# A change to a kernel

A Trainium2 kernel in Tile for eight cores. Each change is traced through the code before it is run; then its result is given, and at the end why.

## The inputs

From the reference program:

~~~python
kernel_name = 'mk_conv_preact_d2_conv_nhwc128_61e03d'
~~~

The reference program's inputs, by name, type and shape, before any split over the cores:

~~~text
x: bfloat16 [32, 56, 56, 128]
L0_conv_rpb_table: bfloat16 [169, 4]
L0_conv_w_qkv: bfloat16 [384, 128]
L0_conv_w_proj: bfloat16 [128, 128]
L0_conv_b_proj: bfloat16 [128]
L1_conv_w0: bfloat16 [128, 128, 32]
L1_conv_w1: bfloat16 [128, 128, 32]
L1_conv_W1: bfloat16 [128, 512]
L1_conv_b1: bfloat16 [512]
L1_conv_W2: bfloat16 [512, 128]
L1_conv_b2: bfloat16 [128]
~~~

## The kernel

This version passes the check below.

~~~python
import numpy as np
import ml_dtypes
from concourse import bass, mybir, libnrt
from concourse.libnrt import PhysicalAddress
BF = mybir.dt.bfloat16
F32 = mybir.dt.float32
ET = mybir.EngineType
ACT = mybir.ActivationFunctionType
ALU = mybir.AluOpType
AX = mybir.AxisListType
NIMG = 4
NM = 32
GROUPS = [list(range(8))]
def input_shard_spec():
    return {"x": (("core_a", "core_b", "hbm"), None, None, None)}
def _consts():
    bf = ml_dtypes.bfloat16
    parts = {}
    parts["ident"] = np.eye(128, dtype=np.float32)
    j2 = np.zeros((128, 128), np.float32)
    for j in range(49):
        j2[48 - j, j] = 1.0
        j2[48 - j, 64 + j] = 1.0
    parts["flip"] = j2
    n = np.arange(56)
    D = np.sqrt(2.0 / 56) * np.cos(np.pi * (2 * n[:, None] + 1) * np.arange(NM)[None, :] / 112.0)
    D[:, 0] = np.sqrt(1.0 / 56)
    R = D[(n + 3) % 56]
    fh = np.zeros((128, 64), np.float32)
    for a in range(2):
        fh[a * 56:(a + 1) * 56, a * NM:(a + 1) * NM] = R
    parts["fwd"] = fh
    valid = np.zeros((128, 1), np.float32)
    valid[0:49] = valid[64:113] = 1.0
    parts["valid"] = np.repeat(valid, 16, 1)
    reg = np.array([1, 1, 1, 1, 2, 2, 2])
    ii, jj = np.meshgrid(np.arange(7), np.arange(7), indexing="ij")
    ii, jj = ii.reshape(-1), jj.reshape(-1)
    def m(bottom, right):
        r = (reg[ii] if bottom else 0 * ii) * 10 + (reg[jj] if right else 0 * jj)
        return (r[:, None] == r[None, :]).astype(np.float32)
    mask = np.zeros((128, 2, 4, 49), np.float32)
    for v in range(2):
        for p in range(4):
            mask[0:49, v, p] = m(False, v == 1)
            mask[64:113, v, p] = m(p == 3, v == 1)
    parts["mask"] = mask.reshape(128, -1)
    ch = np.zeros((4, NM, 4, 56), np.float32)
    for a in range(4):
        ch[a, :, a, :] = R.T
    parts["invh"] = ch.reshape(128, 224)
    cw = np.zeros((4, NM, 7, 4, 2, 4), np.float32)
    for b in range(7):
        for j in range(4):
            for half in range(2):
                for r in range(4):
                    cw[r, :, b, j, half, r] = R[half * 28 + 4 * b + j]
    parts["invw"] = cw.reshape(128, 7 * 32)
    where, off = {}, 0
    for k, v in parts.items():
        where[k] = (off, v.shape[1])
        off += v.shape[1]
    table = np.concatenate(list(parts.values()), 1).astype(bf)
    g = np.kron(np.eye(32), np.ones((4, 4))) / (4.0 * 3136.0)
    return table, where, g.astype(np.float32)
def _rolled(x, j0=0, j1=28):
    lead = (slice(None),) * (len(x.shape) - 3)
    for p0, r0, nr in ((0, 3, 53), (53, 0, 3)):
        for half, lo, hi, w0 in ((0, 0, 28, 3), (1, 0, 25, 31), (1, 25, 28, -25)):
            lo, hi = max(lo, j0), min(hi, j1)
            if lo < hi:
                yield slice(half * 56 + p0, half * 56 + p0 + nr), slice(lo, hi), x[lead + (slice(r0, r0 + nr), slice(w0 + lo, w0 + hi), slice(None))]
def kernel(tc, ins, outs):
    nc = tc.nc
    x, out = ins["x"], outs[0]
    land = [nc.dram_tensor(f"land{i}", [8, 112, 28 * 128], BF) for i in range(NIMG)]
    scr = [nc.dram_tensor(f"scr{i}", [2, 56, 28, 128], BF) for i in range(NIMG)]
    table, where, gmat = _consts()
    ctab = nc.inline_tensor(table, name="c_table")
    cgind = nc.inline_tensor(gmat, name="c_gind")
    consts = tc.sbuf_pool(name="consts", bufs=1)
    keep = consts.__enter__()
    pool1 = tc.sbuf_pool(name="p1", bufs=1)
    sb = pool1.__enter__()
    psum1 = tc.psum_pool(name="ps1", bufs=1)
    ps = psum1.__enter__()
    xs = [keep.tile([112, 28, 128], BF, name=f"x_{i}") for i in range(NIMG)]
    def load_x(i, engines):
        for k, (p_, t_, src) in enumerate(_rolled(x[i])):
            engines[k % len(engines)].dma_start(out=xs[i][p_, t_, :], in_=src)
    load_x(0, [nc.sync, nc.scalar])
    ones = keep.tile([112, 1], BF, name="ones")
    nc.vector.memset(ones[:], 1.0)
    mhalf = keep.tile([128, 1], F32, name="mhalf")
    nc.vector.memset(mhalf[:], -0.5)
    tbl = keep.tile([128, table.shape[1]], BF, name="tbl")
    cut = where["valid"][0] + 16
    nc.scalar.dma_start(out=tbl[:, 0:cut], in_=ctab[:, 0:cut])
    wraw = sb.tile([128, 3, 128], BF, name="wraw")
    nc.sync.dma_start(out=wraw[:], in_=ins["L0_conv_w_qkv"][:].rearrange("(t d) c -> d t c", t=3))
    gind = keep.tile([128, 128], F32, name="gind")
    nc.scalar.dma_start(out=gind[:], in_=cgind[:])
    wpraw = sb.tile([128, 128], BF, name="wpraw")
    nc.sync.dma_start(out=wpraw[:], in_=ins["L0_conv_w_proj"][:])
    tab = keep.tile([49, 7, 28], BF, name="tab")
    for a in range(7):
        src = bass.AP(tensor=ins["L0_conv_rpb_table"], offset=a * 13 * 4, ap=[[4, 7], [52, 7], [1, 28]])
        (nc.sync if a % 2 else nc.scalar).dma_start(out=tab[a * 7:(a + 1) * 7, :, :], in_=src)
    nc.sync.dma_start(out=tbl[:, cut:], in_=ctab[:, cut:])
    def part(name):
        o, n = where[name]
        return tbl[:, o:o + n]
    ident, flip, valid = part("ident"), part("flip"), part("valid")
    fwd, invh, invw = part("fwd")[0:112], part("invh"), part("invw")
    mask = part("mask").rearrange("p (v q i) -> p v q i", v=2, q=4)
    load_x(1, [nc.sync])
    brow = keep.tile([112, 2, 128], BF, name="brow")
    for k, key in enumerate(("L0_conv_b_proj", "L1_conv_b2")):
        nc.sync.dma_start(out=brow[:, k, :], in_=bass.AP(tensor=ins[key], offset=0, ap=[[0, 112], [1, 128]]))
    colr = keep.tile([128, 5], BF, name="colr")
    nc.sync.dma_start(out=colr[:, 0:4], in_=ins["L1_conv_b1"][:].rearrange("(k p) -> p k", p=128))
    nc.sync.dma_start(out=colr[:, 4:5], in_=ins["L0_conv_b_proj"][:].rearrange("(p k) -> p k", k=1))
    w1 = keep.tile([128, 512], BF, name="w1")
    nc.sync.dma_start(out=w1[:], in_=ins["L1_conv_W1"][:])
    w2 = keep.tile([128, 4, 128], BF, name="w2")
    nc.sync.dma_start(out=w2[:], in_=ins["L1_conv_W2"][:].rearrange("(k p) o -> p k o", p=128))
    wm = [keep.tile([128, NM, 128], BF, name=f"wm{k}") for k in range(2)]
    rall = keep.tile([128, NIMG * 8 * 16], F32, name="rall")
    cols = keep.tile([128, 5], F32, name="cols")
    b1 = cols[:, 0:4]
    bsum = keep.tile([112, 128], F32, name="bsum")
    crow = [keep.tile([112, 128], F32, name=f"crow{i}") for i in range(NIMG)]
    ccol = [keep.tile([128, 2], F32, name=f"ccol{i}") for i in range(NIMG)]
    def fourier_tiles(pool, k):
        d = {"x1w": pool.tile([112, 28, 128], BF, name=f"x1w{k}")}
        d["F"] = [pool.tile([128, NM, 56], BF, name=f"F{k}{a}") for a in range(2)]
        d["YT"] = pool.tile([128, 2, 56, NM], BF, name=f"YT{k}")
        d["Y"] = pool.tile([128, 2, 14, 128], BF, name=f"Y{k}")
        return d
    sets = [fourier_tiles(keep, 0)]
    mraw = keep.tile([128, 128, NM], BF, name="mraw")
    NV, NP = 4, 2
    vts = [sb.tile([128, 4, 4, 33], BF, name=f"vt{k}") for k in range(NV)]
    p2s = [sb.tile([128, 16, 128], BF, name=f"pbd{k}") for k in range(NP)]
    xTs = [sb.tile([128, 64, 64], BF, name=f"xT{k}") for k in range(2)]
    kTs = [sb.tile([128, 4 * 392 + 16], BF, name=f"kT{k}") for k in range(3)]
    qms = [sb.tile([128, 4, 4 * 392], BF, name=f"qm{k}") for k in range(2)]
    nc.vector.memset(xTs[0][:, :, 49:64], 0.0)
    for k in range(2):
        nc.gpsimd.memset(qms[k][:].rearrange("p h t -> p (h t)").bitcast(F32), 0.0)
    for k in range(3):
        nc.gpsimd.memset(kTs[k][:, 1568:1584], 0.0)
    for k in range(NP):
        nc.gpsimd.memset(p2s[k][:].rearrange("p g t -> p (g t)").bitcast(F32), 0.0)
        nc.gpsimd.memset(p2s[k][0:64, :, 49:64], 1.0)
        nc.gpsimd.memset(p2s[k][64:128, :, 113:128], 1.0)
    nc.gpsimd.memset(xTs[1][:, :, 49:64], 0.0)
    def gram(gp, xt, j0, j1):
        for j in range(j0, j1):
            nc.tensor.matmul(gp[:, 0:128], lhsT=xt[:, j, :], rhs=xt[:, j, :], start=(j == 0), stop=(j == 27), skip_group_check=True)
            nc.tensor.matmul(gp[:, 128:129], lhsT=xt[:, j, :], rhs=ones[:], start=False, stop=(j == 27), skip_group_check=True)
    class Stats:
        def __init__(self, pool, ps, bufs, shift=None):
            self.pool, self.ps, self.bufs, self.shift = pool, ps, bufs, shift
        def start(self):
            self.gp = self.ps.tile([128, 130], F32, name="g", tag="m", bufs=self.bufs)
        def sums(self):
            pool, gp = self.pool, self.gp
            junk = pool.tile([128, 128], F32, name="junk", bufs=1)
            st = pool.tile([128, 2], F32, name="st", bufs=2)
            nc.vector.tensor_tensor(junk[:], gp[:, 0:128], ident, ALU.mult)
            nc.vector.tensor_copy(st[:, 1:2], gp[:, 128:129])
            nc.vector.tensor_reduce(st[:, 0:1], junk[:], AX.X, ALU.add)
            if self.shift is not None:
                c, nc_ = self.shift
                u = pool.tile([128, 1], F32, name="shu", bufs=2)
                nc.vector.scalar_tensor_tensor(u[:], in0=st[:, 1:2], scalar=2.0, in1=nc_, op0=ALU.mult, op1=ALU.add)
                nc.vector.tensor_tensor(st[:, 1:2], st[:, 1:2], nc_, ALU.add)
                nc.vector.scalar_tensor_tensor(st[:, 0:1], in0=u[:], scalar=c, in1=st[:, 0:1], op0=ALU.mult, op1=ALU.add)
            self.st = st
        def average(self):
            self.mp = self.ps.tile([128, 2], F32, name="mp", tag="m", bufs=self.bufs)
            nc.tensor.matmul(self.mp[:], lhsT=gind[:], rhs=self.st[:], start=True, stop=True)
        def root(self):
            pool = self.pool
            mv = pool.tile([128, 2], F32, name="mv", bufs=2)
            r = pool.tile([128, 1], F32, name="r", bufs=2)
            var = pool.tile([128, 1], F32, name="var", bufs=2)
            nc.vector.tensor_copy(mv[:], self.mp[:])
            nc.vector.tensor_tensor(var[:], mv[:, 1:2], mv[:, 1:2], ALU.mult)
            nc.vector.tensor_tensor(var[:], mv[:, 0:1], var[:], ALU.subtract)
            nc.vector.tensor_scalar(var[:], var[:], 0.0, 1e-5, ALU.max, ALU.add)
            nc.gpsimd.tensor_tensor(r[:], var[:], mhalf[:], ALU.pow)
            self.r, self.mv = r, mv
    wT = sb.tile([128, 384], BF, name="wT")
    wpT = sb.tile([128, 128], BF, name="wpT")
    ebt = sb.tile([128, 2, 4, 4, 49], BF, name="ebt")
    img = [dict() for _ in range(NIMG)]
    fimg = [dict() for _ in range(NIMG)]
    def setup_weights():
        tp = ps.tile([128, 512], BF, name="wtp", tag="m", bufs=4)
        for t in range(3):
            nc.tensor.transpose(tp[:, t * 128:(t + 1) * 128], wraw[:, t, :], ident)
        nc.tensor.transpose(tp[:, 384:512], wpraw[:], ident)
        nc.vector.tensor_copy(wT[:], tp[:, 0:384])
        nc.vector.tensor_copy(wpT[:], tp[:, 384:512])
    def setup_bias():
        bp = ps.tile([128, 196], F32, name="bp", tag="m", bufs=4)
        nc.tensor.matmul(bp[:], lhsT=flip[0:49], rhs=tab[:].rearrange("p a b -> p (a b)"), start=True, stop=True)
        eb = sb.tile([128, 4, 49], BF, name="eb")
        nc.scalar.activation(eb[:], bp[:].rearrange("p (i h) -> p h i", h=4), ACT.Exp)
        for v in range(2):
            for p in range(4):
                nc.vector.tensor_tensor(ebt[:, v, p], eb[:], mask[:, v, p].unsqueeze(1).broadcast_to([128, 4, 49]), ALU.mult)
        for k in range(NV):
            nc.vector.tensor_copy(vts[k][:].rearrange("p q h e -> p (q h) e")[:, :, 32], valid)
    def gram_part(i, j0, j1):
        d = img[i]
        if j0 == 0:
            d["stats"] = Stats(sb, ps, 4)
            d["stats"].start()
        gram(d["stats"].gp, xs[i], j0, j1)
    def weights_a(i):
        d = img[i]
        d["stats"].root()
    def weights_b(i):
        d = img[i]
        r, mv = d["stats"].r, d["stats"].mv
        ws = sb.tile([128, 384], BF, name="ws", bufs=2)
        nmu = sb.tile([128, 1], BF, name="nmu", bufs=2)
        nc.vector.tensor_scalar(nmu[:], mv[:, 1:2], -1.0, None, ALU.mult)
        nc.vector.tensor_scalar(ws[:, 0:128], wT[:, 0:128], r[:], 32.0 ** -0.5, ALU.mult, ALU.mult)
        nc.vector.tensor_scalar(ws[:, 128:384], wT[:, 128:384], r[:], None, ALU.mult)
        d["ws"], d["nmu"] = ws, nmu
    def weights_c(i):
        d = img[i]
        ws, nmu = d["ws"], d["nmu"]
        bq = ps.tile([128, 2], F32, name="bq", tag="m", bufs=4)
        nc.tensor.matmul(bq[:, 0:1], lhsT=ws[:, 0:128], rhs=nmu[:], start=True, stop=True)
        nc.tensor.matmul(bq[:, 1:2], lhsT=ws[:, 256:384], rhs=nmu[:], start=True, stop=True)
        bqv = sb.tile([128, 1], F32, name="bqv", bufs=2)
        nc.vector.tensor_copy(bqv[:], bq[:, 0:1])
        vb = sb.tile([128, 112], BF, name="vb", bufs=2)
        nc.vector.tensor_copy(vb[:], bq[:, 1:2].broadcast_to([128, 112]))
        d["bq"], d["vb"] = bqv, vb
    def constants(i):
        vb = img[i]["vb"]
        cp = ps.tile([128, 129], F32, name="cp", tag="m", bufs=4)
        nc.tensor.matmul(cp[0:112, 0:128], lhsT=vb[:], rhs=wpT[:], start=True, stop=True, skip_group_check=True)
        nc.tensor.matmul(cp[:, 128:129], lhsT=wpT[:], rhs=vb[:, 0:1], start=True, stop=True, skip_group_check=True)
        nc.vector.tensor_tensor(crow[i][:], cp[0:112, 0:128], bsum[:], ALU.add)
        nc.vector.tensor_tensor(ccol[i][:, 0:1], cp[:, 128:129], cols[:, 4:5], ALU.add)
        nc.vector.tensor_scalar(ccol[i][:, 1:2], ccol[i][:, 0:1], 3136.0, None, ALU.mult)
    def xT_part(i, q):
        tp = ps.tile([128, 7, 2, 56], BF, name="xtp", tag="m", bufs=4)
        for j in range(7):
            nc.tensor.transpose(tp[:, j].rearrange("p a b -> p (a b)"), xs[i][:, q * 7 + j, :], ident[0:112, 0:112])
        xT = xTs[i % 2]
        for a in range(2):
            s = 2 * q + a
            dst = xT[:, s * 8:s * 8 + 8, 0:49].rearrange("p w (i j) -> p w i j", j=7)
            src = tp[:, :, a].rearrange("p j (w i) -> p w i j", i=7)
            if a:
                nc.vector.tensor_copy(dst, src)
            else:
                nc.scalar.copy(dst, src)
    def qk(i, s, direct=False):
        d = img[i]
        hf = 2 * i + s // 4
        if s % 4 == 0 and not direct:
            d["qT"] = sb.tile([128, 1568], BF, name="qT", bufs=2)
        kT, qm, ws = kTs[hf % 3], qms[hf % 2], d["ws"]
        c0 = (s % 4) * 392
        rhs = xTs[i % 2][:, s * 8:s * 8 + 8, 0:49]
        qp = ps.tile([128, 392], F32, name="qp", tag="m", bufs=4)
        nc.tensor.matmul(qp[:], lhsT=ws[:, 0:128], rhs=rhs, start=True, stop=True)
        if direct:
            for h in range(4):
                b = slice(32 * h, 32 * h + 32)
                if h < 2:
                    nc.scalar.activation(qm[b, h, c0:c0 + 392], qp[b], ACT.Identity, bias=d["bq"][b])
                else:
                    nc.vector.tensor_scalar(qm[b, h, c0:c0 + 392], qp[b], d["bq"][b], None, ALU.add)
        else:
            nc.scalar.activation(d["qT"][:, c0:c0 + 392], qp[:], ACT.Identity, bias=d["bq"][:])
        kp = ps.tile([128, 392], F32, name="kp", tag="m", bufs=4)
        nc.tensor.matmul(kp[:], lhsT=ws[:, 128:256], rhs=rhs, start=True, stop=True)
        nc.vector.tensor_copy(kT[:, c0:c0 + 392], kp[:])
        if s % 4 == 3 and not direct:
            for h in range(4):
                nc.sync.dma_start(out=qm[32 * h:32 * h + 32, h, :], in_=d["qT"][32 * h:32 * h + 32, :])
    def vee(u):
        i, s = divmod(u, 8)
        vt = vts[u % NV]
        vp = ps.tile([128, 4, 128], F32, name="vp", tag="m", bufs=4)
        for p in range(4):
            w = s * 8 + 2 * p
            nc.tensor.matmul(vp[:, p, :], lhsT=xTs[i % 2][:, w:w + 2, :].rearrange("c w t -> c (w t)"), rhs=img[i]["ws"][:, 256:384], start=True, stop=True)
        nc.scalar.copy(vt[:].rearrange("p q h e -> p (q h) e")[:, :, 0:32], vp[:].rearrange("p q (h e) -> p (q h) e", e=32))
    st = {}
    def scores(u):
        i, s = divmod(u, 8)
        hf = u // 4
        sp = ps.tile([128, 2, 512], F32, name="sp", tag="s", bufs=1)
        for p in range(4):
            for ab in range(2):
                c = ((s % 4) * 8 + 2 * p + ab) * 49
                nc.tensor.matmul(sp[64 * ab:64 * ab + 64, p // 2, (p % 2) * 196:(p % 2) * 196 + 196],
                                 lhsT=kTs[hf % 3][:, c:c + 64], rhs=qms[hf % 2][:, :, c:c + 49], start=True, stop=True)
        pe = sb.tile([128, 16, 49], BF, name="pe", bufs=2)
        nc.scalar.activation(pe[:].rearrange("p (b g) t -> p b (g t)", b=2), sp[:, :, 0:392], ACT.Exp)
        st["pe", u] = pe
    def mult(u):
        pe = st.pop(("pe", u))
        ebv = ebt[:, 1 if u % 8 == 7 else 0].rearrange("p q h t -> p (q h) t")
        p2 = p2s[u % NP]
        nc.gpsimd.tensor_tensor(p2[0:64, :, 0:49], pe[0:64], ebv[0:64], ALU.mult)
        nc.vector.tensor_tensor(p2[64:128, :, 64:113], pe[64:128], ebv[64:128], ALU.mult)
    def attend(u):
        p2, vt = p2s[u % NP], vts[u % NV]
        op = ps.tile([128, 2, 512], F32, name="op", tag="o", bufs=1)
        for p in range(4):
            for h in range(4):
                c = (p % 2) * 132 + h * 33
                nc.tensor.matmul(op[:, p // 2, c:c + 33], lhsT=p2[:, p * 4 + h, :], rhs=vt[:, p, h, :], start=True, stop=True)
        ov = op[:, :, 0:264].rearrange("p b (g e) -> p b g e", e=33)
        rr = rall[:, u * 16:u * 16 + 16].rearrange("p (b g) -> p b g", b=2)
        nc.vector.reciprocal(rr, ov[:, :, :, 32])
        ob = sb.tile([128, 2, 8, 32], BF, name="ob", bufs=2)
        nc.vector.tensor_tensor(ob[:], ov[:, :, :, 0:32], rr.unsqueeze(3).broadcast_to([128, 2, 8, 32]), ALU.mult)
        st["ob", u] = ob
    def oT_part(u):
        i, s = divmod(u, 8)
        d = img[i]
        if s == 0:
            d["oT"] = sb.tile([128, 28, 2, 56], BF, name="oT", bufs=2)
        ob = st.pop(("ob", u))
        tp = ps.tile([128, 4, 128], BF, name="otp", tag="m", bufs=4)
        for p in range(4):
            nc.tensor.transpose(tp[:, p, :], ob[:].rearrange("p b g e -> p (b g e)")[:, p * 128:(p + 1) * 128], ident)
        src = tp[:].rearrange("c p (a t) -> c (p a) t", a=2)[:, :, 0:49].rearrange("c w (i j) -> c j w i", j=7)
        q = s // 2
        dst = d["oT"][:, 7 * q:7 * q + 7, s % 2, :].rearrange("c j (w i) -> c j w i", i=7)
        nc.scalar.copy(dst, src)
    def proj(i, b):
        d = img[i]
        pp = ps.tile([112, 4, 128], F32, name="pp", tag="m", bufs=4)
        for j in range(4):
            nc.tensor.matmul(pp[:, j, :], lhsT=d["oT"][:, 4 * b + j].rearrange("c a h -> c (a h)"), rhs=wpT[:], start=True, stop=True)
        nc.vector.tensor_tensor(xs[i][:, 4 * b:4 * b + 4, :], pp[:], xs[i][:, 4 * b:4 * b + 4, :], ALU.add)
        if b == 6:
            nc.sync.dma_start(out=scr[i][:].rearrange("a h j c -> (a h) (j c)"), in_=xs[i][:].rearrange("p j c -> p (j c)"))
    def load_w(i):
        d = fimg[i]
        d.update(sets[i % 2])
        for a in range(2):
            for half in range(2):
                p0 = a * 56 + half * 28
                nc.sync.dma_start(out=d["x1w"][p0:p0 + 28, :, :], in_=scr[i][half, a::2].rearrange("n j c -> j n c"))
        d["src"] = (d["x1w"], xs[i])
    def dct(ps, bufs, i, a, b):
        n = 8 if b < 3 else 4
        d = fimg[i]
        F, src = d["F"][a], d["src"][a]
        fp = ps.tile([128, 16, NM], F32, name="fp", tag="m", bufs=bufs)
        for k in range(n):
            nc.tensor.matmul(fp[:, 2 * k:2 * k + 2, :].rearrange("c a m -> c (a m)"), lhsT=src[:, 8 * b + k, :], rhs=fwd, start=True, stop=True)
        dst = F[:, :, 16 * b:16 * b + 2 * n].rearrange("c m t -> c t m")
        if b % 2:
            nc.vector.tensor_scalar(dst, fp[:, 0:2 * n, :], d["stats"].r[:], None, ALU.mult)
        else:
            nc.scalar.activation(dst, fp[:, 0:2 * n, :], ACT.Identity, scale=d["stats"].r[:])
        if b == 3:
            nc.vector.tensor_scalar(F[:, 0, :], F[:, 0, :], d["dc"][:], None, ALU.add)
    def mix(ps, bufs, i, a, b):
        d = fimg[i]
        mp = ps.tile([128, 8, 56], F32, name="mix", tag="m", bufs=bufs)
        for k in range(8):
            nc.tensor.matmul(mp[:, k, :], lhsT=wm[a][:, 8 * b + k, :], rhs=d["F"][a][:, 8 * b + k, :], start=True, stop=True)
        dst = d["YT"][:, a, :, 8 * b:8 * b + 8].rearrange("o t m -> o m t")
        if b % 2:
            nc.vector.tensor_copy(dst, mp[:])
        else:
            nc.scalar.copy(dst, mp[:])
    def flipY(ps, bufs, i, a, b):
        d = fimg[i]
        tp = ps.tile([128, 7, 128], BF, name="ytp", tag="m", bufs=bufs)
        yf = d["YT"][:, a].rearrange("o t m -> o (t m)")
        for k in range(7):
            g = 7 * b + k
            nc.tensor.transpose(tp[:, k, :], yf[:, g * 128:(g + 1) * 128], ident)
        if b % 2:
            nc.vector.tensor_copy(d["Y"][:, a, 7 * b:7 * b + 7, :], tp[:])
        else:
            nc.scalar.copy(d["Y"][:, a, 7 * b:7 * b + 7, :], tp[:])
    def dc(pool, i):
        d = fimg[i]
        r, mv = d["stats"].r, d["stats"].mv
        d["dc"] = pool.tile([128, 1], F32, name="dc", bufs=2)
        nc.vector.tensor_tensor(d["dc"][:], ccol[i][:, 0:1], mv[:, 1:2], ALU.subtract)
        nc.vector.tensor_scalar(d["dc"][:], d["dc"][:], r[:], 56.0 ** 0.5, ALU.mult, ALU.mult)
    def prologue(pool, ps, bufs, i):
        d = fimg[i]
        d["stats"] = S = Stats(pool, ps, bufs, (ccol[i][:, 0:1], ccol[i][:, 1:2]))
        def first():
            S.start()
            gram(S.gp, xs[i], 0, 14)
        yield first
        yield lambda: gram(S.gp, xs[i], 14, 28)
        yield S.sums
        yield S.average
        yield S.root
        yield lambda: dc(pool, i)
        for a in (1, 0):
            for b in range(4):
                yield lambda a=a, b=b: dct(ps, bufs, i, a, b)
        yield lambda: nc.gpsimd.tensor_tensor(xs[i][:], xs[i][:], crow[i][:].unsqueeze(1).broadcast_to([112, 28, 128]), ALU.add)
        for a in (1, 0):
            for b in range(4):
                yield lambda a=a, b=b: mix(ps, bufs, i, a, b)
        for a in (1, 0):
            for b in range(2):
                yield lambda a=a, b=b: flipY(ps, bufs, i, a, b)
    eng = {ET.PE, ET.Activation, ET.DVE, ET.Pool}
    NU = NIMG * 8
    PROJ = {5: (0,), 7: (1,), 8: (2,), 9: (3,), 10: (4,), 11: (5, 6)}
    with tc.manual_schedule(engines=eng):
        gram_part(0, 0, 28)
        setup_weights()
        img[0]["stats"].sums()
        xT_part(0, 0)
        img[0]["stats"].average()
        weights_a(0)
        xT_part(0, 1)
        weights_b(0)
        setup_bias()
        weights_c(0)
        for s in range(4):
            qk(0, s, direct=True)
        xT_part(0, 2)
        xT_part(0, 3)
        vee(0)
        scores(0)
        load_x(2, [nc.sync])
        qk(0, 4)
        late = []
        for t in range(NU + 4):
            i, k = divmod(t, 8)
            nx = i + 1
            if 0 <= t - 2 < NU:
                attend(t - 2)
            if 0 <= t - 1 < NU:
                mult(t - 1)
            if t + 1 < NU:
                vee(t + 1)
            if t == 0:
                gram_part(1, 0, 28)
            if nx < NIMG:
                if k == 0:
                    img[nx]["stats"].sums()
                if k == 1:
                    img[nx]["stats"].average()
                    weights_a(nx)
                if k == 2:
                    weights_b(nx)
                    xT_part(nx, 0)
                if k == 3:
                    weights_c(nx)
                if 3 <= k < 6:
                    xT_part(nx, k - 2)
            if t == 2:
                constants(0)
            if nx < NIMG and k == 6:
                constants(nx)
            if t > 0 and t + 5 < NU + 1 and t + 4 < NU:
                qk(*divmod(t + 4, 8))
            if nx + 1 < NIMG and k >= 4:
                gram_part(nx + 1, 7 * (k - 4), 7 * (k - 3))
            for pi in (i - 1, i):
                if 0 <= pi < NIMG:
                    for b in PROJ.get(t - 8 * pi, ()):
                        proj(pi, b)
            if 0 <= t - 3 < NU:
                oT_part(t - 3)
            if 0 < t < NU:
                scores(t)
            for _ in range((len(late) + NU + 3 - t) // (NU + 4 - t)):
                late.pop(0)()
            if t == 0:
                nc.vector.tensor_copy(cols[:], colr[:])
                nc.vector.tensor_tensor(bsum[:], brow[:, 0, :], brow[:, 1, :], ALU.add)
            if t == 3:
                load_x(3, [nc.sync])
            if t in (4, 13):
                nc.sync.dma_start(out=mraw[:], in_=ins[f"L1_conv_w{t // 13}"][:])
            if t in range(6, 12) or t in range(15, 21):
                w, o = (0, t - 6) if t < 14 else (1, t - 15)
                o0, o1 = o * 128 // 6 // 2 * 2, (o + 1) * 128 // 6 // 2 * 2
                nc.gpsimd.tensor_copy(wm[w][:, :, o0:o1], mraw[:, o0:o1, :].rearrange("i o m -> i m o"))
            if t == 21:
                load_w(0)
            if t == 25:
                late = list(prologue(sb, ps, 4, 0))
    psum1.__exit__(None, None, None)
    pool1.__exit__(None, None, None)
    CUTS = [(28,)] * (NIMG - 1) + [(8, 16, 24, 28)]
    with (
        tc.sbuf_pool(name="p2", bufs=1) as sb,
        tc.psum_pool(name="ps2", bufs=1) as ps,
        tc.collective(replica_groups=GROUPS, shared_outs=[t[:] for t in land], sems=sum(len(c) for c in CUTS)) as cc,
    ):
        sets.append(fourier_tiles(sb, 1))
        sem = list(cc.sems)
        def idct(i, b):
            Y = fimg[i]["Y"]
            ip = ps.tile([128, 448], F32, name="ip", tag="i", bufs=1)
            for g in range(2):
                nc.tensor.matmul(ip[:, g * 224:(g + 1) * 224], lhsT=Y[:, 1, 2 * b + g, :], rhs=invh, start=(g == 0), stop=False, skip_group_check=True)
            for g in range(14):
                o_ = ip[:].rearrange("o (j a h) -> o j a h", j=4, a=2)[:, :, :, 4 * g:4 * g + 4]
                nc.tensor.matmul(o_, lhsT=Y[:, 0, g, :], rhs=invw[:, 32 * b:32 * b + 32].rearrange("p (j a h) -> p j a h", j=4, a=2),
                                 start=False, stop=(g == 13), skip_group_check=True)
            hT = sb.tile([128, 448], BF, name="hT", bufs=2)
            nc.scalar.copy(hT[:], ip[:])
            fimg[i]["hT", b] = hT
        def ffn1(i, b):
            hT = fimg[i].pop(("hT", b))
            h1 = sb.tile([128, 4, 448], BF, name="h1", bufs=2)
            for k in range(4):
                fp = ps.tile([128, 448], F32, name="f1", tag="f", bufs=3)
                nc.tensor.matmul(fp[:], lhsT=w1[:, k * 128:(k + 1) * 128], rhs=hT[:], start=True, stop=True)
                if k % 2 == 0:
                    nc.scalar.activation(h1[:, k, :], fp[:], ACT.Relu, bias=b1[:, k:k + 1])
                else:
                    nc.vector.tensor_scalar(h1[:, k, :], fp[:], b1[:, k:k + 1], 0.0, ALU.add, ALU.max)
            fimg[i]["h1", b] = h1
        def ffn2(i, b):
            h1 = fimg[i].pop(("h1", b))
            if b == 0:
                fimg[i]["ot"] = sb.tile([112, 28, 128], BF, name="ot", bufs=2)
            op = ps.tile([112, 4, 128], F32, name="f2", tag="f2", bufs=1)
            for j in range(4):
                for k in range(4):
                    nc.tensor.matmul(op[:, j, :], lhsT=h1[:, k, j * 112:(j + 1) * 112], rhs=w2[:, k, :], start=(k == 0), stop=(k == 3), skip_group_check=True)
            nc.vector.tensor_tensor(fimg[i]["ot"][:, 4 * b:4 * b + 4, :], op[:], xs[i][:, 4 * b:4 * b + 4, :], ALU.add)
        with tc.manual_schedule(engines={ET.PE, ET.Activation, ET.DVE}):
            idct(0, 0)
            for i in range(NIMG):
                fill = []
                if i + 1 < NIMG:
                    load_w(i + 1)
                    fill = list(prologue(sb, ps, 3, i + 1))
                n = len(fill)
                j0 = 0
                for b in range(7):
                    part_ = fill[n * b // 7:n * (b + 1) // 7]
                    m = len(part_)
                    ffn1(i, b)
                    for f in part_[:m // 2]:
                        f()
                    if b + 1 < 7:
                        idct(i, b + 1)
                    elif i + 1 < NIMG:
                        pass
                    for f in part_[m // 2:]:
                        f()
                    ffn2(i, b)
                    if 4 * b + 4 in CUTS[i]:
                        if b == 6 and i + 1 < NIMG:
                            idct(i + 1, 0)
                        _gather(tc, cc, i, sem.pop(0), fimg[i]["ot"], land[i], out, j0, 4 * b + 4)
                        j0 = 4 * b + 4
    consts.__exit__(None, None, None)
def _gather(tc, cc, i, sem, ot, land, out, j0, j1):
    nc = tc.nc
    for arm in tc.SwitchCoreId([ET.Pool]):
        rank = arm.logical % 8
        root = arm.logical - rank
        phys = lambda l: libnrt.logical_to_physical_core_id(l, arm.node_id_4, trn_type="TRN2")
        dphys = phys(root)
        dpa = PhysicalAddress.from_phys(dphys, node_id=arm.node_id_4)
        if rank:
            mask = libnrt.get_dma_mask_from_physical(arm.pa.phys % 128, dphys % 128)
            dst = land[rank].rearrange("p (j c) -> p j c", c=128)[:, j0:j1, :]
            cc.remote_dma(dst, ot[:, j0:j1, :], remote_sem=sem, pid=dpa.pnc, routing_id=dpa.rid, dma_engine_mask=mask)
        else:
            total = sum(bin(libnrt.get_dma_mask_from_physical(phys(root + r) % 128, dphys % 128)).count("1") for r in range(1, 8))
            cc.wait_entry_barrier(synchronizes=[land[:]])
            cc.wait_inc(sem, total, acquire=[land[:]])
    lv = land[:].rearrange("r p (j c) -> r p j c", c=128)
    for arm in tc.SwitchCoreId([ET.SP]):
        if arm.logical % 8 == 0:
            for ps, ts, dst in _rolled(out[i], j0, j1):
                nc.sync.dma_start(out=dst, in_=ot[ps, ts, :])
            for ps, ts, dst in _rolled(out[4 + i::4], j0, j1):
                nc.sync.dma_start(out=dst, in_=lv[1:, ps, ts, :])
~~~

## The check

Each version is built for the chip and then run in the instruction-level simulator with its race detector on. The run must end, and the outputs must be finite and agree with the reference within bounds. A version can fail by a data race, a semaphore race, a deadlock, NaN or inf, wrong values, a read of memory that it has not written, or a refusal by the build. The simulator fills memory that was never written with NaN and refuses most reads of bytes that still belong to an earlier tile. Tile gives a tile its slot at its first write; tiles of one tag take their slots in the order in which the code first writes them, while other ready work may be reordered; a deadlock over slots is found when the kernel is built. The race detector takes semaphore waits and drains, with what follows from them, as order. Queue order serves between TensorE's matmuls and transposes, except in the row-tile case below; on another engine it does not order a compute instruction's write after an earlier compute instruction's read, whatever the distance. It also counts as data races, when nothing orders them, two engines on one PSUM bank and 32-partition quadrant, reads included; two matmuls from different row tiles of one tiling mode into one bank and quadrant; and two Pool instructions in which different Q7 cores both read or both write the same 16 partitions, the cores being counted from each operand's start partition. A wait on an engine's compute instruction covers its earlier compute instructions. Most reads of SBUF or PSUM bytes last written under another tensor's name are refused, padding included.

## Change 1, to the kernel above

~~~diff
--- before.py
+++ after.py
@@ -150,6 +150,7 @@
         nc.gpsimd.memset(qms[k][:].rearrange("p h t -> p (h t)").bitcast(F32), 0.0)
     for k in range(3):
         nc.gpsimd.memset(kTs[k][:, 1568:1584], 0.0)
+    nc.gpsimd.memset(kTs[0][:, 392:408], 0.0)
     for k in range(NP):
         nc.gpsimd.memset(p2s[k][:].rearrange("p g t -> p (g t)").bitcast(F32), 0.0)
         nc.gpsimd.memset(p2s[k][0:64, :, 49:64], 1.0)
@@ -178,9 +179,11 @@
                 nc.vector.tensor_tensor(st[:, 1:2], st[:, 1:2], nc_, ALU.add)
                 nc.vector.scalar_tensor_tensor(st[:, 0:1], in0=u[:], scalar=c, in1=st[:, 0:1], op0=ALU.mult, op1=ALU.add)
             self.st = st
+            busy(dve=600)
         def average(self):
             self.mp = self.ps.tile([128, 2], F32, name="mp", tag="m", bufs=self.bufs)
             nc.tensor.matmul(self.mp[:], lhsT=gind[:], rhs=self.st[:], start=True, stop=True)
+            busy(dve=400)
         def root(self):
             pool = self.pool
             mv = pool.tile([128, 2], F32, name="mv", bufs=2)
@@ -192,6 +195,33 @@
             nc.vector.tensor_scalar(var[:], var[:], 0.0, 1e-5, ALU.max, ALU.add)
             nc.gpsimd.tensor_tensor(r[:], var[:], mhalf[:], ALU.pow)
             self.r, self.mv = r, mv
+    load = {"act": 0, "dve": 0}
+    def slot():
+        m = max(load.values())
+        for k in load:
+            load[k] = max(load[k], m - 700) - m
+    def busy(act=0, dve=0):
+        load["act"] += act
+        load["dve"] += dve
+    def evac(dst, src, bias=None, scale=None, relu=False, cost=(0, 0)):
+        if load["act"] + cost[0] <= load["dve"] + cost[1]:
+            load["act"] += cost[0]
+            if bias is None and scale is None:
+                nc.scalar.copy(dst, src)
+            elif scale is not None:
+                nc.scalar.activation(dst, src, ACT.Identity, scale=scale)
+            else:
+                nc.scalar.activation(dst, src, ACT.Relu if relu else ACT.Identity, bias=bias)
+        else:
+            load["dve"] += cost[1]
+            if bias is None and scale is None:
+                nc.vector.tensor_copy(dst, src)
+            elif scale is not None:
+                nc.vector.tensor_scalar(dst, src, scale, None, ALU.mult)
+            elif relu:
+                nc.vector.tensor_scalar(dst, src, bias, 0.0, ALU.add, ALU.max)
+            else:
+                nc.vector.tensor_scalar(dst, src, bias, None, ALU.add)
     wT = sb.tile([128, 384], BF, name="wT")
     wpT = sb.tile([128, 128], BF, name="wpT")
     ebt = sb.tile([128, 2, 4, 4, 49], BF, name="ebt")
@@ -202,18 +232,18 @@
         for t in range(3):
             nc.tensor.transpose(tp[:, t * 128:(t + 1) * 128], wraw[:, t, :], ident)
         nc.tensor.transpose(tp[:, 384:512], wpraw[:], ident)
-        nc.vector.tensor_copy(wT[:], tp[:, 0:384])
-        nc.vector.tensor_copy(wpT[:], tp[:, 384:512])
+        nc.scalar.copy(wT[:], tp[:, 0:384])
+        nc.scalar.copy(wpT[:], tp[:, 384:512])
     def setup_bias():
         bp = ps.tile([128, 196], F32, name="bp", tag="m", bufs=4)
         nc.tensor.matmul(bp[:], lhsT=flip[0:49], rhs=tab[:].rearrange("p a b -> p (a b)"), start=True, stop=True)
-        eb = sb.tile([128, 4, 49], BF, name="eb")
         nc.scalar.activation(eb[:], bp[:].rearrange("p (i h) -> p h i", h=4), ACT.Exp)
-        for v in range(2):
-            for p in range(4):
-                nc.vector.tensor_tensor(ebt[:, v, p], eb[:], mask[:, v, p].unsqueeze(1).broadcast_to([128, 4, 49]), ALU.mult)
         for k in range(NV):
-            nc.vector.tensor_copy(vts[k][:].rearrange("p q h e -> p (q h) e")[:, :, 32], valid)
+            nc.gpsimd.tensor_copy(vts[k][:].rearrange("p q h e -> p (q h) e")[:, :, 32], valid)
+    eb = sb.tile([128, 4, 49], BF, name="eb")
+    def setup_mask(v):
+        for p in range(4):
+            nc.vector.tensor_tensor(ebt[:, v, p], eb[:], mask[:, v, p].unsqueeze(1).broadcast_to([128, 4, 49]), ALU.mult)
     def gram_part(i, j0, j1):
         d = img[i]
         if j0 == 0:
@@ -260,10 +290,7 @@
             s = 2 * q + a
             dst = xT[:, s * 8:s * 8 + 8, 0:49].rearrange("p w (i j) -> p w i j", j=7)
             src = tp[:, :, a].rearrange("p j (w i) -> p w i j", i=7)
-            if a:
-                nc.vector.tensor_copy(dst, src)
-            else:
-                nc.scalar.copy(dst, src)
+            evac(dst, src, cost=(378, 473))
     def qk(i, s, direct=False):
         d = img[i]
         hf = 2 * i + s // 4
@@ -274,21 +301,24 @@
         rhs = xTs[i % 2][:, s * 8:s * 8 + 8, 0:49]
         qp = ps.tile([128, 392], F32, name="qp", tag="m", bufs=4)
         nc.tensor.matmul(qp[:], lhsT=ws[:, 0:128], rhs=rhs, start=True, stop=True)
-        if direct:
-            for h in range(4):
-                b = slice(32 * h, 32 * h + 32)
-                if h < 2:
-                    nc.scalar.activation(qm[b, h, c0:c0 + 392], qp[b], ACT.Identity, bias=d["bq"][b])
-                else:
-                    nc.vector.tensor_scalar(qm[b, h, c0:c0 + 392], qp[b], d["bq"][b], None, ALU.add)
-        else:
-            nc.scalar.activation(d["qT"][:, c0:c0 + 392], qp[:], ACT.Identity, bias=d["bq"][:])
+        if not direct:
+            evac(d["qT"][:, c0:c0 + 392], qp[:], bias=d["bq"][:], cost=(471, 533))
         kp = ps.tile([128, 392], F32, name="kp", tag="m", bufs=4)
         nc.tensor.matmul(kp[:], lhsT=ws[:, 128:256], rhs=rhs, start=True, stop=True)
-        nc.vector.tensor_copy(kT[:, c0:c0 + 392], kp[:])
+        if not direct:
+            evac(kT[:, c0:c0 + 392], kp[:], cost=(378, 473))
+        else:
+            d["direct"] = (kT, qm, c0, qp, kp)
         if s % 4 == 3 and not direct:
             for h in range(4):
                 nc.sync.dma_start(out=qm[32 * h:32 * h + 32, h, :], in_=d["qT"][32 * h:32 * h + 32, :])
+    def qk_evac():
+        d = img[0]
+        kT, qm, c0, qp, kp = d.pop("direct")
+        for h in range(4):
+            b = slice(32 * h, 32 * h + 32)
+            evac(qm[b, h, c0:c0 + 392], qp[b], bias=d["bq"][b], cost=(471, 533))
+        evac(kT[:, c0:c0 + 392], kp[:], cost=(378, 473))
     def vee(u):
         i, s = divmod(u, 8)
         vt = vts[u % NV]
@@ -296,7 +326,7 @@
         for p in range(4):
             w = s * 8 + 2 * p
             nc.tensor.matmul(vp[:, p, :], lhsT=xTs[i % 2][:, w:w + 2, :].rearrange("c w t -> c (w t)"), rhs=img[i]["ws"][:, 256:384], start=True, stop=True)
-        nc.scalar.copy(vt[:].rearrange("p q h e -> p (q h) e")[:, :, 0:32], vp[:].rearrange("p q (h e) -> p (q h) e", e=32))
+        evac(vt[:].rearrange("p q h e -> p (q h) e")[:, :, 0:32], vp[:].rearrange("p q (h e) -> p (q h) e", e=32), cost=(478, 597))
     st = {}
     def scores(u):
         i, s = divmod(u, 8)
@@ -309,6 +339,7 @@
                                  lhsT=kTs[hf % 3][:, c:c + 64], rhs=qms[hf % 2][:, :, c:c + 49], start=True, stop=True)
         pe = sb.tile([128, 16, 49], BF, name="pe", bufs=2)
         nc.scalar.activation(pe[:].rearrange("p (b g) t -> p b (g t)", b=2), sp[:, :, 0:392], ACT.Exp)
+        busy(act=704)
         st["pe", u] = pe
     def mult(u):
         pe = st.pop(("pe", u))
@@ -316,6 +347,7 @@
         p2 = p2s[u % NP]
         nc.gpsimd.tensor_tensor(p2[0:64, :, 0:49], pe[0:64], ebv[0:64], ALU.mult)
         nc.vector.tensor_tensor(p2[64:128, :, 64:113], pe[64:128], ebv[64:128], ALU.mult)
+        busy(dve=477)
     def attend(u):
         p2, vt = p2s[u % NP], vts[u % NV]
         op = ps.tile([128, 2, 512], F32, name="op", tag="o", bufs=1)
@@ -328,6 +360,7 @@
         nc.vector.reciprocal(rr, ov[:, :, :, 32])
         ob = sb.tile([128, 2, 8, 32], BF, name="ob", bufs=2)
         nc.vector.tensor_tensor(ob[:], ov[:, :, :, 0:32], rr.unsqueeze(3).broadcast_to([128, 2, 8, 32]), ALU.mult)
+        busy(dve=770)
         st["ob", u] = ob
     def oT_part(u):
         i, s = divmod(u, 8)
@@ -341,13 +374,14 @@
         src = tp[:].rearrange("c p (a t) -> c (p a) t", a=2)[:, :, 0:49].rearrange("c w (i j) -> c j w i", j=7)
         q = s // 2
         dst = d["oT"][:, 7 * q:7 * q + 7, s % 2, :].rearrange("c j (w i) -> c j w i", i=7)
-        nc.scalar.copy(dst, src)
+        evac(dst, src, cost=(378, 473))
     def proj(i, b):
         d = img[i]
         pp = ps.tile([112, 4, 128], F32, name="pp", tag="m", bufs=4)
         for j in range(4):
             nc.tensor.matmul(pp[:, j, :], lhsT=d["oT"][:, 4 * b + j].rearrange("c a h -> c (a h)"), rhs=wpT[:], start=True, stop=True)
         nc.vector.tensor_tensor(xs[i][:, 4 * b:4 * b + 4, :], pp[:], xs[i][:, 4 * b:4 * b + 4, :], ALU.add)
+        busy(dve=602)
         if b == 6:
             nc.sync.dma_start(out=scr[i][:].rearrange("a h j c -> (a h) (j c)"), in_=xs[i][:].rearrange("p j c -> p (j c)"))
     def load_w(i):
@@ -366,10 +400,7 @@
         for k in range(n):
             nc.tensor.matmul(fp[:, 2 * k:2 * k + 2, :].rearrange("c a m -> c (a m)"), lhsT=src[:, 8 * b + k, :], rhs=fwd, start=True, stop=True)
         dst = F[:, :, 16 * b:16 * b + 2 * n].rearrange("c m t -> c t m")
-        if b % 2:
-            nc.vector.tensor_scalar(dst, fp[:, 0:2 * n, :], d["stats"].r[:], None, ALU.mult)
-        else:
-            nc.scalar.activation(dst, fp[:, 0:2 * n, :], ACT.Identity, scale=d["stats"].r[:])
+        evac(dst, fp[:, 0:2 * n, :], scale=d["stats"].r[:], cost=(150 + 53 * n, 130 + 67 * n))
         if b == 3:
             nc.vector.tensor_scalar(F[:, 0, :], F[:, 0, :], d["dc"][:], None, ALU.add)
     def mix(ps, bufs, i, a, b):
@@ -378,10 +409,7 @@
         for k in range(8):
             nc.tensor.matmul(mp[:, k, :], lhsT=wm[a][:, 8 * b + k, :], rhs=d["F"][a][:, 8 * b + k, :], start=True, stop=True)
         dst = d["YT"][:, a, :, 8 * b:8 * b + 8].rearrange("o t m -> o m t")
-        if b % 2:
-            nc.vector.tensor_copy(dst, mp[:])
-        else:
-            nc.scalar.copy(dst, mp[:])
+        evac(dst, mp[:], cost=(424, 531))
     def flipY(ps, bufs, i, a, b):
         d = fimg[i]
         tp = ps.tile([128, 7, 128], BF, name="ytp", tag="m", bufs=bufs)
@@ -389,10 +417,7 @@
         for k in range(7):
             g = 7 * b + k
             nc.tensor.transpose(tp[:, k, :], yf[:, g * 128:(g + 1) * 128], ident)
-        if b % 2:
-            nc.vector.tensor_copy(d["Y"][:, a, 7 * b:7 * b + 7, :], tp[:])
-        else:
-            nc.scalar.copy(d["Y"][:, a, 7 * b:7 * b + 7, :], tp[:])
+        evac(d["Y"][:, a, 7 * b:7 * b + 7, :], tp[:], cost=(798, 531))
     def dc(pool, i):
         d = fimg[i]
         r, mv = d["stats"].r, d["stats"].mv
@@ -404,10 +429,9 @@
         d["stats"] = S = Stats(pool, ps, bufs, (ccol[i][:, 0:1], ccol[i][:, 1:2]))
         def first():
             S.start()
-            gram(S.gp, xs[i], 0, 14)
+            gram(S.gp, xs[i], 0, 28)
+            S.sums()
         yield first
-        yield lambda: gram(S.gp, xs[i], 14, 28)
-        yield S.sums
         yield S.average
         yield S.root
         yield lambda: dc(pool, i)
@@ -433,20 +457,23 @@
         weights_a(0)
         xT_part(0, 1)
         weights_b(0)
+        qk(0, 0, direct=True)
+        weights_c(0)
+        qk_evac()
+        vee(0)
+        scores(0)
         setup_bias()
-        weights_c(0)
-        for s in range(4):
-            qk(0, s, direct=True)
+        qk(0, 1, direct=True)
+        qk_evac()
+        setup_mask(0)
         xT_part(0, 2)
         xT_part(0, 3)
-        vee(0)
-        scores(0)
         load_x(2, [nc.sync])
-        qk(0, 4)
         late = []
         for t in range(NU + 4):
             i, k = divmod(t, 8)
             nx = i + 1
+            slot()
             if 0 <= t - 2 < NU:
                 attend(t - 2)
             if 0 <= t - 1 < NU:
@@ -472,8 +499,13 @@
                 constants(0)
             if nx < NIMG and k == 6:
                 constants(nx)
-            if t > 0 and t + 5 < NU + 1 and t + 4 < NU:
-                qk(*divmod(t + 4, 8))
+            if t < 2:
+                qk(0, t + 2, direct=True)
+                qk_evac()
+                qk(0, 2 * t + 4)
+                qk(0, 2 * t + 5)
+            elif t + 5 < NU and t > 2:
+                qk(*divmod(t + 5, 8))
             if nx + 1 < NIMG and k >= 4:
                 gram_part(nx + 1, 7 * (k - 4), 7 * (k - 3))
             for pi in (i - 1, i):
@@ -487,14 +519,15 @@
             for _ in range((len(late) + NU + 3 - t) // (NU + 4 - t)):
                 late.pop(0)()
             if t == 0:
+                setup_mask(1)
                 nc.vector.tensor_copy(cols[:], colr[:])
                 nc.vector.tensor_tensor(bsum[:], brow[:, 0, :], brow[:, 1, :], ALU.add)
-            if t == 3:
+            if t == 6:
                 load_x(3, [nc.sync])
-            if t in (4, 13):
-                nc.sync.dma_start(out=mraw[:], in_=ins[f"L1_conv_w{t // 13}"][:])
-            if t in range(6, 12) or t in range(15, 21):
-                w, o = (0, t - 6) if t < 14 else (1, t - 15)
+            if t in (3, 11):
+                nc.sync.dma_start(out=mraw[:], in_=ins[f"L1_conv_w{t // 11}"][:])
+            if t in range(5, 11) or t in range(13, 19):
+                w, o = (0, t - 5) if t < 12 else (1, t - 13)
                 o0, o1 = o * 128 // 6 // 2 * 2, (o + 1) * 128 // 6 // 2 * 2
                 nc.gpsimd.tensor_copy(wm[w][:, :, o0:o1], mraw[:, o0:o1, :].rearrange("i o m -> i m o"))
             if t == 21:
@@ -511,9 +544,10 @@
     ):
         sets.append(fourier_tiles(sb, 1))
         sem = list(cc.sems)
+        NB = 8
         def idct(i, b):
             Y = fimg[i]["Y"]
-            ip = ps.tile([128, 448], F32, name="ip", tag="i", bufs=1)
+            ip = ps.tile([128, 448], F32, name="ip", tag="m", bufs=NB)
             for g in range(2):
                 nc.tensor.matmul(ip[:, g * 224:(g + 1) * 224], lhsT=Y[:, 1, 2 * b + g, :], rhs=invh, start=(g == 0), stop=False, skip_group_check=True)
             for g in range(14):
@@ -521,55 +555,53 @@
                 nc.tensor.matmul(o_, lhsT=Y[:, 0, g, :], rhs=invw[:, 32 * b:32 * b + 32].rearrange("p (j a h) -> p j a h", j=4, a=2),
                                  start=False, stop=(g == 13), skip_group_check=True)
             hT = sb.tile([128, 448], BF, name="hT", bufs=2)
-            nc.scalar.copy(hT[:], ip[:])
+            evac(hT[:], ip[:], cost=(424, 531))
             fimg[i]["hT", b] = hT
         def ffn1(i, b):
             hT = fimg[i].pop(("hT", b))
             h1 = sb.tile([128, 4, 448], BF, name="h1", bufs=2)
             for k in range(4):
-                fp = ps.tile([128, 448], F32, name="f1", tag="f", bufs=3)
+                fp = ps.tile([128, 448], F32, name="f1", tag="m", bufs=NB)
                 nc.tensor.matmul(fp[:], lhsT=w1[:, k * 128:(k + 1) * 128], rhs=hT[:], start=True, stop=True)
-                if k % 2 == 0:
-                    nc.scalar.activation(h1[:, k, :], fp[:], ACT.Relu, bias=b1[:, k:k + 1])
-                else:
-                    nc.vector.tensor_scalar(h1[:, k, :], fp[:], b1[:, k:k + 1], 0.0, ALU.add, ALU.max)
+                evac(h1[:, k, :], fp[:], bias=b1[:, k:k + 1], relu=True, cost=(518, 592))
             fimg[i]["h1", b] = h1
         def ffn2(i, b):
             h1 = fimg[i].pop(("h1", b))
             if b == 0:
                 fimg[i]["ot"] = sb.tile([112, 28, 128], BF, name="ot", bufs=2)
-            op = ps.tile([112, 4, 128], F32, name="f2", tag="f2", bufs=1)
+            op = ps.tile([112, 4, 128], F32, name="f2", tag="m", bufs=NB)
             for j in range(4):
                 for k in range(4):
                     nc.tensor.matmul(op[:, j, :], lhsT=h1[:, k, j * 112:(j + 1) * 112], rhs=w2[:, k, :], start=(k == 0), stop=(k == 3), skip_group_check=True)
             nc.vector.tensor_tensor(fimg[i]["ot"][:, 4 * b:4 * b + 4, :], op[:], xs[i][:, 4 * b:4 * b + 4, :], ALU.add)
+            busy(dve=602)
+        fill = []
+        sent = [0] * NIMG
         with tc.manual_schedule(engines={ET.PE, ET.Activation, ET.DVE}):
             idct(0, 0)
-            for i in range(NIMG):
-                fill = []
-                if i + 1 < NIMG:
+            for t in range(7 * NIMG + 1):
+                i, b = divmod(t, 7)
+                slot()
+                if b == 0 and i + 1 < NIMG:
                     load_w(i + 1)
-                    fill = list(prologue(sb, ps, 3, i + 1))
-                n = len(fill)
-                j0 = 0
-                for b in range(7):
-                    part_ = fill[n * b // 7:n * (b + 1) // 7]
-                    m = len(part_)
+                    fill = list(prologue(sb, ps, NB, i + 1))
+                n = -(-len(fill) // (7 - b))
+                now, fill = fill[:n], fill[n:]
+                if t < 7 * NIMG:
                     ffn1(i, b)
-                    for f in part_[:m // 2]:
-                        f()
-                    if b + 1 < 7:
-                        idct(i, b + 1)
-                    elif i + 1 < NIMG:
-                        pass
-                    for f in part_[m // 2:]:
-                        f()
-                    ffn2(i, b)
-                    if 4 * b + 4 in CUTS[i]:
-                        if b == 6 and i + 1 < NIMG:
-                            idct(i + 1, 0)
-                        _gather(tc, cc, i, sem.pop(0), fimg[i]["ot"], land[i], out, j0, 4 * b + 4)
-                        j0 = 4 * b + 4
+                for f in now[:n // 2]:
+                    f()
+                if t:
+                    ffn2(*divmod(t - 1, 7))
+                for f in now[n // 2:]:
+                    f()
+                if t + 1 < 7 * NIMG:
+                    idct(*divmod(t + 1, 7))
+                if t:
+                    pi, pb = divmod(t - 1, 7)
+                    if 4 * pb + 4 in CUTS[pi]:
+                        _gather(tc, cc, pi, sem.pop(0), fimg[pi]["ot"], land[pi], out, sent[pi], 4 * pb + 4)
+                        sent[pi] = 4 * pb + 4
     consts.__exit__(None, None, None)
 def _gather(tc, cc, i, sem, ot, land, out, j0, j1):
     nc = tc.nc
~~~

### Trace

1. Hunks in order.
- Pool memset of `kTs[0][:, 392:408]`.
- `busy` calls, and helpers `slot`, `busy`, `evac`, which pick ACT or DVE from a Python dict `load`.
- `wT`, `wpT` copied on ACT; the `vts` column 32 on Pool; `eb` hoisted; `setup_mask(v)` split out.
- `xT_part`, `qk`, `vee`, `oT_part`, `dct`, `mix`, `flipY`, `idct`, `ffn1` evacuate through `evac`.
- `qk(direct)` defers evacuation to `qk_evac`.
- `prologue` merges the gram halves and `sums`.
- The start order, `qk` timing, and the times of `load_x(3)`, `mraw`, `wm` move.
- Phase 2 puts all PSUM under tag "m" with `NB = 8`, and the loop becomes flat with `ffn2` one step late.

2. Does `scores(0)` now read unwritten keys? It runs after only `qk(0, 0)`, which writes `kT` columns 0:392. The last key slice is c = 7·49 = 343, so 343:407. The new memset covers 392:408, written under the same tile's name. The queries reach 392 exactly. The gap is filled.

3. `scores(1)` runs at t=1 with c up to 735, keys to 799, which needs `qk(0, 2)` (784:1176). That is written at t=0. `scores(2)` reaches 1127+64 = 1191 and needs `qk(0, 3)`, written at t=1. `scores(3)` ends at 1519+64 = 1583, inside the older memset 1568:1584. All keys have a writer first.

4. Are the `qk` units complete? t=0 gives (0,2),(0,4),(0,5); t=1 gives (0,3),(0,6),(0,7); t=2 none; t=3 to 26 give units 8 to 31. With (0,0),(0,1) before the loop, all 32 appear once. `d["qT"]` is made at s=4 (t=0) and sent at s=7 (t=1), before `scores(4)`.

5. Does the earlier `qk` outrun its inputs? At t=3 `qk(1, 0)` needs `ws` from `weights_b(1)` at t=2, `bq` from `weights_c(1)` earlier in t=3, and `xT_part(1, 0)` from t=2. At t=5, s=2 needs q=1, made at t=3. At t=7, s=4 needs q=2, made at t=4; at t=9, s=6 needs q=3, made at t=5. For image 0, `xT_part(0, 2)` and `(0, 3)` precede the loop, and units 4 to 7 read them. Inputs lead.

6. Buffer reuse. Half hf fills `qms[hf % 2]` at t=4hf-2; the last reader of half hf-2 is at 4hf-5. `kTs[hf % 3]` starts at 4hf-5; the last reader of hf-3 is at 4hf-9. `ws` has two slots: image 2's is written at t=10, in the slot of image 0, last read at t=6. `bqv` for image 2 comes at t=11, after `qk(1, 7)` at t=10. Tile puts waits on these anyway, and none of them points forward in program order.

7. PSUM slots before the loop, tag "m", 4: g, wtp, xtp, mp, xtp, qp, kp, bq, vp. `weights_c(0)` allocates bq while qp and kp are live: three live tiles. The others before them are evacuated by earlier code (`root` for mp, `xT_part` for xtp). `qk_evac` then frees qp and kp before `vee(0)`. In the loop, t=0 has g freed by `sums` before `qk(0, 2)`; from k=4 a g stays live until the next image's k=0, leaving three slots while at most one or two tiles are pending. No build deadlock shows.

8. `qk_evac` may send quadrants of one qp bank to ACT and DVE. The slices are partitions 32h:32h+32, one quadrant each. The PSUM page of the Trainium skill states that different quadrants of one bank run clean, and the removed direct branch split them likewise. For evacuations of a whole bank by different engines, as in `xT_part` where both halves may go either way, Tile serialises same-bank pairs of engines.

9. Operand legality of `evac`. `dst` is SBUF bf16 throughout, the source is PSUM, and ACT and DVE may both read PSUM at any dtype. DVE forms use one PSUM tensor and a [P,1] scalar. `qp[b]` with `d["bq"][b]` shares start partition 32h. `bias` and `scale` never come together. Column patterns have at most three free dims, as in the older DVE `xT` copy. Legal.

10. New Pool work: `nc.gpsimd.tensor_copy(vts[k]...[:, :, 32], valid)` reads `tbl` and writes SBUF, no PSUM. It starts at partition 0, so each core keeps its own 16 partitions; no other Pool instruction writes `vts`. `vee(0)` writes columns 0:32 of the same rows, disjoint bytes. The first reader is `attend(0)` at t=2.

11. `setup_mask(0)` comes before the loop; `mult(0)` is at t=1. `setup_mask(1)` is at the end of t=0; its first use is `mult(7)` at t=8. `eb` is written in `setup_bias`, before both. `cols` and `bsum` are set at t=0; `constants(0)` is at t=2.

12. `mraw`: loads at t=3 (`w0`) and t=11 (`w1`, 11 // 11 = 1). Conversions run t=5..10 with o=0..5, and t=13..18 with o=0..5. `load_x(3)` at t=6 precedes `gram_part(3, ...)` at t=12.

13. The prologue list is 1+1+1+1+8+1+8+4 = 25. In phase 1 it is set at the end of t=25; t=26 pops (25+9)//10 = 3, and t=35 divides by 1 and pops all. Gram order keeps `start=(j == 0)` first in its bank.

14. Phase 2, t=0: load image 1, n = ceil(25/7) = 4; `ffn1(0,0)`, two fills, two fills, `idct(0,1)`. t=6: n takes all the rest, then `idct(1,0)`, so `flipY` precedes it. t=7: `ffn1(1,0)`, `ffn2(0,6)`, gather 0. t=28: i=4, n=0, only `ffn2(3,6)` and its gather. Could `h1` with two slots lock? `ffn1(t)` needs the slot of t-2, freed by `ffn2(t-2)` in step t-1. `hT` has two: `idct(t+1)` needs that of t-1, already read by `ffn1(t-1)`.

15. Banks: "m" is now the only tag of ps2; 8 tiles of at most 2048 bytes fill exactly 8 banks. Each tile's evacuation comes before eight more allocations. DVE's evacuation in `ffn2` waits on Pool's `crow` add to `xs[i]`, which waits only on earlier work, `dct` matmuls among it; no cycle.

16. Gathers: for images 0..2 only pb=6; for image 3, pb=1,3,5,6: seven in all, matching `sems`. `sent[pi]` gives 0,8,16,24. `ot` is two-deep; image 2's first write at t=15 follows gather 0 at t=7. Core 0's Pool waits only on the other cores' sends, which need nothing back from its later work.

17. Set reuse: `load_w(2)` at t=7 writes set 0's `x1w`, last read in phase 1; `Y` of set 0 is last read by `idct(0,6)` at t=5, and image 2's `flipY` comes later. Python names: `busy` and `evac` are defined before any call, and the choice is the same on every core.

18. Weighing: the riskiest new access is `scores(0)` reading keys 392:407 before `qk(0, 1)`, closed by `nc.gpsimd.memset(kTs[0][:, 392:408], 0.0)`. Next is the single PSUM tag, which fits eight banks exactly. No fault was found; a pass is forecast.

Verdict before the run: it passes the check (chance of passing: 85 in 100).

### Result

The version passed the check.

## Why change 1 passed

A near version read memory that it had not written, or went out of bounds:

~~~text
concourse.bass_interp.WorkerFailure: Worker process crashed during simulation: 1 (exit code 1), 2 (exit code 1), 3 (exit code 1), 4 (exit code 1), 5 (exit code 1), 6 (exit code 1), 7 (exit code 1), 8 (exit code 1)
Worker 1 raised RuntimeError: Attempt to read data for sbuf tensor kT0_177 (id: 48) accessed memory that's partially uninitialized
(The other workers' errors are in this exception's `raised`, and on stderr.)
~~~

From that version to this one:

~~~diff
--- before.py
+++ after.py
@@ -151,4 +151,5 @@
     for k in range(3):
         nc.gpsimd.memset(kTs[k][:, 1568:1584], 0.0)
+    nc.gpsimd.memset(kTs[0][:, 392:408], 0.0)
     for k in range(NP):
         nc.gpsimd.memset(p2s[k][:].rearrange("p g t -> p (g t)").bitcast(F32), 0.0)
~~~

The change moves `scores(0)` ahead of `qk(0, 1)`. Each score matmul takes 64 key columns, `lhsT=kTs[hf % 3][:, c:c + 64]`, although a window holds 49. In `scores(0)` the last window has c = 7·49 = 343, so it reads columns 343:407, while `qk(0, 0)` with its `qk_evac()` has written only 0:392. Columns 392:407 have no other writer by then: `kTs[k][:, 1568:1584]` covers only the tail. The added `nc.gpsimd.memset(kTs[0][:, 392:408], 0.0)` writes them under the tile's own name. `qk_evac` for `qk(0, 1)` later overwrites 392:784 with real keys.

The near version differs by that line alone, and its message names the tile: a read of `kT0_177` "accessed memory that's partially uninitialized". The message names no instruction, but the missing line covers only columns 392:408, and the only read of them written before `qk(0, 1)` is the last-window matmul of `scores(0)`.

The rule comes from the check: most reads of bytes never written are refused, even for padding. Before the change, `for s in range(4): qk(0, s, direct=True)` filled 0:1568 before `scores(0)`, and the tail memset covered the rest.

The trace in hindsight. The forecast was right. Step 2 decided it: 343:407 against 0:392, closed by the memset; step 18 named the same access as the riskiest. Step 16's count holds: image 3's cuts 8, 16, 24, 28 give pb 1, 3, 5, 6, and 3 + 4 = 7; its "`sent[pi]` gives 0,8,16,24" is for image 3, while images 0 to 2 have 0 alone. Step 16 is false in "Core 0's Pool waits only on the other cores' sends": `cc.wait_inc` as called here runs nothing on Pool and holds no engine, while core 0's later reads and writes of `land` wait for that count. Step 7's list for before the loop stops at vp and leaves out bp, the second qp and kp and two more xtp, and its account of the loop covers only some trips by hand, so its "no build deadlock" rested partly on a sample. The pass settles that doubt, and those over the single tag "m" with eight banks and the Pool writes to `vts`, for the simulator; a chip run is not run.

To carry over. When a consumer is moved ahead of some of a buffer's producers, compare the full width it reads, padding included, with what has been written by then; here a 64-column key slice overran a 392-column chunk by 15 columns.
